# A change to a kernel

A Trainium2 kernel in raw Bass. Each change is traced through the code before it is run; then its result is given, and at the end why.

## The inputs

The reference program's inputs, by name, type and shape:

~~~text
x: float32 [8, 256, 256]
ctx_2048: float32 [8, 77, 512]
mask_BxS2_ik0: int32 [8, 77]
g_xattn: float32 [2]
g_ffn: float32 [2]
L0_xattn_b: float32 [1]
L0_ffn_gate_w: float32 [64, 256]
L0_ffn_gate_bias: float32 [64]
L0_ffn_Wg: float32 [64, 176, 256]
L0_ffn_Wu: float32 [64, 176, 256]
L0_ffn_Wd: float32 [64, 256, 176]
L0_ffn_Sg: float32 [352, 256]
L0_ffn_Su: float32 [352, 256]
L0_ffn_Sd: float32 [256, 352]
L1_xattn_w_qkv: float32 [768, 256]
L1_xattn_w_proj: float32 [256, 256]
L1_xattn_b_proj: float32 [256]
L1_ffn_norm_w: float32 [256]
L1_ffn_w1: float32 [1024, 256]
L1_ffn_w3: float32 [1024, 256]
L1_ffn_w2: float32 [256, 1024]
L1_ffn_gate_w: float32 [8, 256]
L1_ffn_a1: float32 [8, 16, 256]
L1_ffn_b1: float32 [8, 1024, 16]
L1_ffn_a3: float32 [8, 16, 256]
L1_ffn_b3: float32 [8, 1024, 16]
L1_ffn_a2: float32 [8, 16, 1024]
L1_ffn_b2: float32 [8, 256, 16]
~~~

## The kernel

This version passes the check below. Parts that the changes do not touch are left out, as marked.

~~~python
from contextlib import ExitStack
import concourse.bass as bass
from concourse import mybir
F32 = mybir.dt.float32
F32R = mybir.dt.float32r
BF16 = mybir.dt.bfloat16
FP16 = mybir.dt.float16
I32 = mybir.dt.int32
ALU = mybir.AluOpType
ACT = mybir.ActivationFunctionType
AX = mybir.AxisListType.X
P = 128
BATCH, SEQ, D = 8, 256, 256
# ... lines 14 to 22 left out
H1, DH1 = 16, 16
HP1 = H1 // 2
# ... lines 25 to 28 left out
ORDER = [4 * g + h for g in range(H1 // 4) for h in (0, 2, 1, 3)]
NG1 = H1 // HG1
# ... lines 31 to 72 left out
def after(eng, sem, count):
    if not (isinstance(count, int) and count <= 0):
        eng.wait_ge(sem, count)
def bass_flamingo(nc, A, out):
    with ExitStack() as ctx:
# ... lines 78 to 96 left out
        ident = sb("ident", [P, P])
# ... lines 98 to 165 left out
        with ExitStack() as region:
# ... lines 167 to 180 left out
            nmx = s("nmx", [P, TB * H1])
# ... lines 182 to 262 left out
        ps = ctx.enter_context(nc.psum_tensor("ps", [P, 8, 512], F32))
# ... lines 264 to 295 left out
        d_s, d_mx, d_exp, d_pt, d_eva, d_evd, d_pv, d_au, d_rec, d_rx, d_den, d_att, d_pr, d_x = (
            sem(n) for n in ("d_s", "d_mx", "d_exp", "d_pt", "d_eva", "d_evd", "d_pv", "d_au", "d_rec", "d_rx", "d_den", "d_att", "d_pr", "d_x"))
# ... lines 298 to 310 left out
        def pairs(eng, body, n=NT, ahead=2):
            body(0, 0, 0)
            body(1, 1, 0)
            with eng.Fori(1, (n - ahead) // 2) as i:
# ... lines 315 to 321 left out
        def blocks(eng, body, extra=1, load=None):
# ... lines 323 to 328 left out
            with eng.Fori(1, NBLK // BLOCKS - 1) as i:
# ... lines 330 to 333 left out
        def table(eng, row, first, n, low, high):
            _, values = nc.values_load_multi_w_load_instructions(
# ... lines 336 to 344 left out
        STEPS = TB * H1
# ... lines 346 to 348 left out
        U_K, U_Q, U_V, U_ROWS = 1, 2, 3, 4
# ... lines 350 to 358 left out
        def unit_needs(j):
            return -1 if j < U_K else U_K - 1 if j < U_ROWS else U_Q if rows_of(j)[0] else U_K
# ... lines 361 to 366 left out
        def rows_of(j):
            is_q = 1 - (j - U_ROWS) % 2
            return 1 - is_q if j >= UNITS - 2 else is_q, 2 * ((j - U_ROWS) // 2)
# ... lines 370 to 401 left out
        def batches(eng, body, ahead=1):
            body(0, 0, 0)
            with eng.Fori(0, (BATCH - ahead) // 2) as i:
# ... lines 405 to 421 left out
        def _(sp):
# ... lines 423 to 463 left out
            with sp.Fori(1, NT // 2) as i:
# ... lines 465 to 470 left out
            with sp.Fori(1, E0 // WSLOT) as i:
# ... lines 472 to 502 left out
            def load_values(b):
                if b >= 2:
                    sp.wait_ge(d_pv, H1 * (b - 1))
# ... lines 506 to 559 left out
        def _(pool):
            own = Chain(pool, pool_own)
            pool.memset(zero[:], 0.0).then_inc(const_ready, 1)
            own.step(pool.memset(ident[:], 0.0))
# ... lines 564 to 568 left out
            own.step(pool.affine_select(out=ident[:], in_=ident[:], compare_op=ALU.not_equal, fill=1.0, base=0,
# ... lines 570 to 613 left out
            with pool.Fori(1, FILL_AT // 2) as i:
# ... lines 615 to 626 left out
            with pool.Fori(FILL_AT // 2 + 1, FILLED_AT // 2 - 1) as i:
# ... lines 628 to 702 left out
            def context(b, r):
# ... lines 704 to 710 left out
                pool.tensor_tensor(ktmp[:], rows.bitcast(F32), klow[:].unsqueeze(2).broadcast_to([P, HP1, NKEY]), ALU.mult).then_inc(d_ck, 1)
# ... lines 712 to 718 left out
            def spread_rec(b, g):
# ... lines 720 to 722 left out
                pool.tensor_copy(recX[:], rec[:, g, :, :].rearrange("p h t -> p t h").unsqueeze(3).broadcast_to([P, TB, HG1, P // HG1])).then_inc(d_rx, 1)
# ... lines 724 to 781 left out
            def f_masks(b):
# ... lines 783 to 785 left out
                for kind in range(3):
                    pool.tensor_copy(maskS[:, kind, :, :].rearrange("p t (e r) -> p t e r", e=E1),
                                     selE[:, kind, tiles, :].unsqueeze(3).broadcast_to([P, TB, E1, R1]))
                pool.tensor_copy(maskS[:, 3, :, :], rho[:, tiles].unsqueeze(2).broadcast_to([P, TB, ER])).then_inc(f_low, 1)
# ... lines 790 to 815 left out
        def _(act):
# ... lines 817 to 915 left out
            def d_unit(b, r, j):
                act.wait_ge(d_p, UNITS * b + j + 1)
                bank, _ = unit_bank(b, j)
                two = ps[:, bank, :].rearrange("p (c n) -> p c n", c=DC)
# ... lines 920 to 923 left out
                elif j == U_V:
                    for e in range(2):
                        i = act.copy(v1[:, r, 1:3, :, 3 * e, :], ps[:, bank, :].rearrange("p (t h e d) -> p t h e d", t=TB, h=HP1, e=2)[:, :, :, e, :])
                elif j == U_Q:
                    i = act.activation(kqh[:, 1, :, :], two, ACT.Copy, scale=float(DH1) ** -0.5)
                else:
                    m, p = rows_of(j)
                    if m:
                        for h in range(2):
                            rows = slice(h * (P // 2), (h + 1) * (P // 2))
                            i = act.copy(qP[rows, p:p + 2, h, :], ps[rows, bank, :].rearrange("p (c n) -> p c n", c=DC))
# ... lines 935 to 942 left out
            def d_copy_pT(b, k):
                h, t = k // TB, k % TB
                act.wait_ge(d_pt, STEPS * b + k + 1)
                after(act, d_pv, H1 * b + h - 2 * HPV + 1)
                act.copy(pT[:, h % (2 * HPV), :, t * P:(t + 1) * P], ps[:, 5 + k % 2, 0:3 * P].rearrange("p (c n) -> p c n", c=3)).then_inc(d_eva, 1)
            def d_copy_group(b, g):
                act.wait_ge(d_pv, H1 * b + HG1 * (g + 1))
# ... lines 950 to 963 left out
                act.copy(lT[0][:, r, :, :, :], lF).then_inc(f_low, 1)
            def f_copy_half():
                act.wait_ge(f_half, 1)
                act.wait_ge(d_ck, CK * BATCH)
                act.copy(maskT[:, 0, 0:2, :], ps[:, HEAD_BANK, :].rearrange("p (k n) -> p k n", k=2)).then_inc(f_half, 1)
            def f_copy_rest():
                act.wait_ge(f_low, LOW_TURNED)
                act.copy(maskT[:, 0, 2:4, :], ps[:, HEAD_BANK, :].rearrange("p (k n) -> p k n", k=2)).then_inc(f_low, 1)
            def e_exp(tiles, phase):
                act.wait_ge(e_sel, SEL_STEPS * phase + SEL_LESS)
                act.activation(pr[:, tiles, :], pr[:, tiles, :], ACT.Exp).then_inc(e_sel, 1)
            def f_head(k):
                if k == SELECT_AT[0]:
                    e_exp(EARLY_E, 0)
                if k == HEAD_HIGH_AT:
                    act.wait_ge(d_p, UNITS * BATCH)
                    act.wait_ge(d_el, len(RESTS) * BATCH)
                    f_high_nT(0, 0, 0)
                if k == HEAD_HALF_AT + 1:
                    f_copy_half()
                if k == HEAD_TURN_AT + 1:
                    f_copy_rest()
                if k == HEAD_COPY_AT:
                    act.wait_ge(d_s, STEPS * (BATCH - 1))
                    f_high_lT(0, 0)
            def d_batch(b, r, i):
                for k in range(STEPS):
                    if n := at_step(b, k + AHEAD - 1):
                        d_softmax(*n)
                    if last_batch(b):
                        f_head(k)
                    for j, steps in enumerate(unit_at(b)):
                        if k == steps[-1] + 1 and not last_batch(b):
                            d_unit(b + 1, 1 - r, j)
                    if k % 2:
                        d_copy_pT(b, k)
                    if n := group_end(b, k, COPY_AT):
                        d_copy_group(*n)
            for j in range(UNITS):
                d_unit(0, 0, j)
            for k in range(AHEAD - 1):
                d_softmax(0, k)
            batches(act, d_batch)
            d_copy_group(BATCH - 1, NG1 - 1)
            def f_silu(b, f, second):
                n = chunk(b, f)
                act.wait_ge(f_d if second else f_h, n + 1)
                after(act, f_g2 if second else f_g1, n)
                act.activation(sl[:, int(second), :], ps[:, f % 4, 0:SEQ], ACT.Silu).then_inc(f_s2 if second else f_s1, 1)
            def f_high_g(b, f):
                n = chunk(b, f)
                act.wait_ge(f_g1, n + 1)
                act.wait_ge(f_g2, n + 1)
                after(act, f_dn, n - 1)
                act.copy(gT[0][:, f % 2, :, :], gg[:, f % 2, :, :]).then_inc(f_gh, 1)
                act.wait_ge(f_gs, n + 1)
                act.copy(gsT[0][:, f % 2, :], gsum[:, f % 2, :]).then_inc(f_gsh, 1)
            def f_batch(b, r, i):
                for f in range(FC1):
                    if f == LATE_EXP_AT and isinstance(b, int) and b == 0:
                        e_exp(LATE_E, 1)
                    if f == PREP_AT + 1 and not last_batch(b):
                        f_copy_masks(b + 1, 1 - r)
                    f_silu(b, f, False)
                    if f == LOW_AT + 1 and not last_batch(b):
                        f_high_lT(b + 1, 1 - r)
                    if n := chunk_back(b, f, 1):
                        f_silu(*n, True)
                        f_high_g(*n)
                    if f == OUT_AT and not last_batch(b):
                        f_high_nT(b + 1, 1 - r, i + r)
            batches(act, f_batch)
            f_silu(BATCH - 1, FC1 - 1, True)
            f_high_g(BATCH - 1, FC1 - 1)
        @block.tensor
        def _(pe):
            def mm(o, lhsT, rhs, start, stop, **kw):
                return pe.matmul(o, lhsT, rhs, start=start, stop=stop, **kw)
            def transpose_n(bank, r):
                for c in range(DC):
# ... lines 1044 to 1049 stand in the diff
                transpose_n(0, r).then_inc(a_t, 1)
            def a_scores(t, r, b):
                pe.wait_ge(a_nT, t + 1)
                after(pe, a_sub, t - 1)
                for c in range(DC):
                    last = mm(ps[:, 1 + 2 * r + c, 0:HC0 * NKEY], nT[:, r, c, :], kA[:, bass.ds(DC * b + c, 1), :], True, True)
                last.then_inc(a_s, 1)
            def a_step(t, r, i):
                pe.wait_ge(a_exp, t + 1)
                after(pe, a_pT, 2 * t)
                for h in range(H0):
                    last = pe.transpose(ps[0:NKEY, 5 + h // HC0, (h % HC0) * P:(h % HC0 + 1) * P], pA[:, r, h, :], ident[:])
                last.then_inc(a_pt, 1)
                if not (isinstance(t, int) and t + 2 >= NT):
                    a_scores(t + 2, r, i + 1)
                if not (isinstance(t, int) and t + 3 >= NT):
                    a_transpose(t + 3, 1 - r)
                after(pe, a_od, t)
                n = DH0 + 1
                for h in range(H0):
                    if h % HC0 == 0:
                        pe.wait_ge(a_pT, 2 * t + h // HC0 + 1)
                    last = mm(ps[:, 7, h * n:(h + 1) * n], pTA[:, h, :], vA[:, bass.ds(i, 1), h, :], True, True)
                last.then_inc(a_o, 1)
            a_transpose(0, 0)
            a_transpose(1, 1)
            pe.wait_ge(ld_k, 16 * HC0)
            a_scores(0, 0, 0)
            a_transpose(2, 0)
            a_scores(1, 1, 0)
            pe.wait_ge(ld_a, 16 * BATCH)
            pairs(pe, a_step, ahead=4)
            pe.wait_ge(ld_b, 32)
            pe.wait_ge(a_nT, NT)
            pe.wait_ge(a_sub, NT)
            def b_transpose(t):
                pe.wait_ge(b_n, t + 1)
                after(pe, b_nT, t - 1)
                for c in range(DC):
                    last = pe.transpose(ps[:, 3 * (t % 2), c * P:(c + 1) * P], nB[:, t, c * P:(c + 1) * P], ident[:])
                last.then_inc(b_t, 1)
            b_transpose(0)
            for t in range(NT):
                if t + 1 < NT:
                    b_transpose(t + 1)
                pe.wait_ge(b_nT, t + 1)
                after(pe, b_sig, t - 1)
                for c in range(DC):
                    last = mm(ps[:, 1 + t % 2, 0:E0], nT[:, t % 2, c, :], gw0[:, c, :], c == 0, c == DC - 1)
                last.then_inc(b_l, 1)
            pe.wait_ge(ld_sh, 32)
            pe.wait_ge(b_nT, NT)
            pe.wait_ge(b_sig, NT)
            pe.wait_ge(a_od, NT)
            pe.wait_ge(a_pT, 2 * NT)
            def transpose_rows(slot, bank, at=0):
                for c in range(DC):
                    last = pe.transpose(ps[:, bank, at + c * P:at + (c + 1) * P], xg[:, slot, c * P:(c + 1) * P], ident[:])
                return last
            def transpose_h(slot, bank, at=0):
                for c in range(2):
                    last = pe.transpose(ps[0:IC, bank, at + c * P:at + (c + 1) * P], hC[:, slot, c * IC:(c + 1) * IC], ident[:])
                return last
            def s_transpose(t, r, i):
                pe.wait_ge(s_x[r], 16 * (i + 1))
                after(pe, s_xT, t)
                transpose_rows(r, 0).then_inc(s_tx, 1)
            def s_down(t, r):
                after(pe, s_y, t)
                pe.wait_ge(s_hT, t + 1)
                for f in range(2):
                    for c in range(2):
                        last = mm(ps[:, 6, 0:D], hT[:, f, c, :], wdn[:, f, c, :], f == 0 and c == 0, f == 1 and c == 1)
                last.then_inc(c_dn, 1)
            def s_transpose_h(t):
                pe.wait_ge(s_h, 2 * t + 2)
                after(pe, s_hT, t)
                for f in range(2):
                    last = transpose_h(f, 4, 2 * P * f)
                last.then_inc(s_th, 1)
            def s_step(t, r, i):
                first = isinstance(t, int) and t == 0
                pe.wait_ge(s_xT, t + 1)
                for f in range(2):
                    after(pe, s_silu, 2 * t + f - 1)
                    after(pe, s_u, 2 * t + f - 1)
                    for c in range(DC):
                        last = mm(ps[:, 2 + f, 0:GU], xT[:, r, c, :], wgu[:, f, c, :], c == 0, c == DC - 1)
# ... lines 1138 to 1145 left out
            def places():
                pe.wait_ge(b_sel, 1)
                HT = NT // 2
                for g in range(2):
                    mm(ps[:, POS[g], :], triu[:], selb[:, g * HT:(g + 1) * HT, :], True, False)
                    mm(ps[:, POS[g], :], onesb[:], cselb[:, g * HT:(g + 1) * HT, :], False, True)
                mm(ps[:, 7, 0:E0], onesb[:], cselb[:, NT, :], True, True).then_inc(b_pos, 1)
            def block_rows():
                pe.wait_ge(b_eb, 1)
                for g in range(2):
                    n = min(P, NBLK - g * P)
                    last = mm(ps[0:1, 7, P * (g + 1):P * (g + 1) + n], eB[:, g:g + 1], ident[:, 0:n], True, True)
                last.then_inc(b_pos, 1)
            def onehots(t, r):
                for k in range(TOPK):
                    pe.wait_ge(b_oh, TOPK * t + k + 1)
                    if k == DVE_K:
                        pe.wait_ge(b_ohp, t + 1)
                    start = isinstance(t, int) and t == 0 and k == 0
                    stop = isinstance(t, int) and t == NT - 1 and k == TOPK - 1
                    mm(ps[:, POS[1], 0:NBLK], ohP[:, r, k, :], ohB[:, r, k, :], start, stop).then_inc(b_ohu, 1)
            s_transpose(0, 0, 0)
            s_step(0, 0, 0)
            s_step(1, 1, 0)
            with pe.Fori(1, PLACES_AT // 2) as i:
                for r in range(2):
                    s_step(2 * i + r, r, i)
            places()
            for t in range(PLACES_AT, FILL_AT):
                s_step(t, t % 2, t // 2)
            block_rows()
            def step_and_onehots(t, r, i):
                s_step(t, r, i)
                for s in range(2):
                    onehots(2 * t - 2 * FILL_AT + s, 2 * r + s)
            step_and_onehots(FILL_AT, 0, FILL_AT // 2)
            step_and_onehots(FILL_AT + 1, 1, FILL_AT // 2)
            with pe.Fori(FILL_AT // 2 + 1, FILLED_AT // 2 - 1) as i:
                for r in range(2):
                    step_and_onehots(2 * i + r, r, i)
            for t in range(FILLED_AT - 2, FILLED_AT):
                step_and_onehots(t, t % 2, t // 2)
            for t in range(FILLED_AT, NT):
                s_step(t, t % 2, t // 2)
            s_transpose_h(NT - 1)
            s_down(NT - 1, (NT - 1) % 2)
            pe.wait_ge(s_u, 2 * NT)
            pe.wait_ge(s_silu, 2 * NT)
            pe.wait_ge(s_hT, NT)
            pe.wait_ge(s_y, NT)
            pe.wait_ge(s_xT, NT)
            slots = {}
            def load_slot(j):
                if j < NRUN:
                    slots[j] = pe.value_load(slot_row[0:1, j:j + 1], min_val=NSH, max_val=NSH + WSLOT - 1)
            def c_transpose(b):
                if b == NRUN:
                    return
                pe.wait_ge(c_g[b % XS], 16 * (b // XS + 1))
                after(pe, c_xT, b - 1)
                transpose_rows(b % XS, b % 2).then_inc(c_tx, 1)
            def c_step(j):
                n = j
                if j < NRUN:
                    slot = slots[j]
                    pe.wait_ge(c_xT, j + 1)
                    after(pe, c_h, j - 1)
                    for c in range(DC):
                        last = mm(ps[:, 2 + n % 2, 0:GU], xT[:, n % 2, c, :], wgu[:, bass.ds(slot, 1), c, :], c == 0, c == DC - 1)
                    last.then_inc(c_gu, 1)
                    load_slot(j + 2)
                    c_transpose(j + 1)
                if j > 0:
                    s2 = (n - 1) % 2
                    slot = slots[j - 1]
                    pe.wait_ge(c_hT, j)
                    after(pe, c_y, j - 2)
                    for c in range(2):
                        last = mm(ps[:, 6 + s2, 0:D], hT[:, s2, c, :], wdn[:, bass.ds(slot, 1), c, :], c == 0, c == 1)
                    last.then_inc(c_dn, 1)
                if j < NRUN:
                    pe.wait_ge(c_h, j + 1)
                    after(pe, c_hT, j - 1)
                    transpose_h(n % 2, 4 + n % 2).then_inc(c_th, 1)
            pe.wait_ge(b_idx, 1)
            for j in range(2):
                load_slot(j)
            c_transpose(0)
            for j in range(NRUN + 1):
                c_step(j)
            pe.wait_ge(ld_d, 64)
            pe.wait_ge(c_xT, NRUN)
# ... lines 1238 to 1243 stand in the diff
                if last_unit in RESTS:
                    pe.wait_ge(d_el, len(RESTS) * b + RESTS.index(last_unit) + 1)
                if unit_needs(j) > last_unit:
                    pe.wait_ge(d_ea, UNITS * b + unit_needs(j) + 1)
                if j < U_K:
                    pe.wait_ge(d_n, TB * b + TB)
                    for r in range(TB):
                        for c in range(DC):
                            last = pe.transpose(ps[:, bank, (c * TB + r) * P:(c * TB + r + 1) * P], nS[:, r, c * P:(c + 1) * P], ident[:])
                elif j in (U_K, U_Q):
                    at = D if j == U_K else 0
                    for g in parts:
                        for c in range(DC):
                            last = mm(ps[:, bank, g * SEQ:(g + 1) * SEQ], wqkv[:, c, at + g * P:at + (g + 1) * P], nTD[:, c, :], c == 0, c == DC - 1)
                elif j == U_V:
                    for r in parts:
                        for c in range(DC):
                            last = mm(ps[:, bank, r * D:(r + 1) * D], nTD[:, c, r * P:(r + 1) * P], wqkv[:, c, 2 * D:3 * D], c == 0, c == DC - 1)
# ... lines 1262 to 1267 stand in the diff
                        p = p0 + e
                        o = ps[:, bank, e * SEQ:(e + 1) * SEQ]
                        mm(o, place[:, 2 - 2 * m, p % NPAR, :], kqh[:, m, p // NPAR, :], True, False)
                        last = mm(o, place[:, 3 - 2 * m, p % NPAR, :], kql[:, m, p // NPAR, :], False, True)
                if 1 in parts:
                    last.then_inc(d_p, 1)
            def d_scores(b, k, s):
                h, t = head_of(k), k % TB
                if k % (TB * 4) == 0:
                    pe.wait_ge(d_ea, UNITS * b + U_ROWS + 2 * (k // (TB * 4)) + 2)
                if k == 0:
                    pe.wait_ge(d_ck, CK * (b + 1))
                after(pe, d_exp, STEPS * b + last_in_bank(k) + 1)
                mm(ps[:, score_bank(k), 0:NKP], qP[:, h // 2, h % 2, t * P:(t + 1) * P], kM[:, s, h // 2, :], True, True).then_inc(d_s, 1)
            KEYS_AT = (0, NKEY, NKEY + P)
            def d_transpose(b, k):
                pe.wait_ge(d_exp, STEPS * b + k + 1)
                after(pe, d_eva if k % 2 else d_evd, H1 * b + k // 2)
                for c, at in enumerate(KEYS_AT):
                    last = pe.transpose(ps[:, 5 + k % 2, c * P:(c + 1) * P], pD[:, k % AHEAD, at:at + P], ident[:])
                last.then_inc(d_pt, 1)
            def d_values(b, h0, s, i):
                g = h0 // HG1
                if h0 == 0:
                    pe.wait_ge(d_cv[s], 32 * (i + 1))
                pe.wait_ge(d_eva, H1 * b + h0 + HPV)
                pe.wait_ge(d_evd, H1 * b + h0 + HPV)
                if h0 % HG1 == 0:
                    after(pe, d_au, NG1 * b + g)
                for c, rows in enumerate((NKEY, P, P)):
                    for n in range(h0, h0 + HPV):
                        h = ORDER[n]
                        at = 32 * (h // 2 % HQ)
                        last = mm(ps[at:at + 32, 4, 0:SEQ], v1[0:rows, s, c, h // 2, 2 * (h % 2):2 * (h % 2) + 2, :].rearrange("p a d -> p (a d)"), pT[0:rows, n % (2 * HPV), c, :],
                                  c == 0 and h % 2 == 0, c == 2 and h % 2 == 1, skip_group_check=True)
                        if c == 2:
                            last.then_inc(d_pv, 1)
            def d_sums(b, g):
                pe.wait_ge(d_rx, NG1 * b + g + 1)
                after(pe, d_att, NG1 * b + g)
                if g == E_SUMS and not (isinstance(b, int) and b == 0):
                    pe.wait_ge(e_in, E_STEPS * b)
                after(pe, d_x, TB * b)
                for t in range(TB):
                    last = pe.transpose(ps[:, 3, t * P:(t + 1) * P], recX[:, t, :, :].rearrange("p h n -> p (h n)"), ident[:])
                last.then_inc(d_den, 1)
            def d_project(b, t, part):
                if part == 0:
                    pe.wait_ge(d_att, NG1 * (b + 1))
                    after(pe, d_x, TB * b + t)
                for g in range(part * NG1 // 2, (part + 1) * NG1 // 2):
                    last = mm(ps[:, 3, D:2 * D], attN[:, g, t * P:(t + 1) * P], wproj[:, g, :], g == 0, g == NG1 - 1)
                if part:
                    last.then_inc(d_pr, 1)
            def e_turn(b, r):
                pe.wait_ge(e_in, E_STEPS * b + E_NORMED[1] if r == 0 else e_copied(b, 0))
                pe.wait_ge(d_x, TB * (b + 1))
                pe.wait_ge(d_att, NG1 * (b + 1) + E_SUMS)
                for c in range(DC):
                    last = pe.transpose(ps[:, 3, D + c * P:D + (c + 1) * P], nS[:, r, c * P:(c + 1) * P], ident[:])
                last.then_inc(e_in, 1)
            def e_logits(b, bank, at):
                pe.wait_ge(ld_e, 16 * 5)
                pe.wait_ge(e_in, e_copied(b, TB - 1))
                for r in range(TB):
                    for c in range(DC):
                        last = mm(ps[:, bank, at + r * E1:at + (r + 1) * E1], nTs[:, c, r * P:(r + 1) * P], ga13[:, c, 0:E1], c == 0, c == DC - 1)
                last.then_inc(e_in, 1)
            def head_masks(kind):
                for j in range(2):
                    for t in range(TB):
                        at = j * SEQ + t * P
                        last = pe.transpose(ps[:, HEAD_BANK, at:at + P], maskS[:, kind + j, t, :], ident[:])
                return last
            def f_head(k):
                if k == HEAD_HALF_AT:
                    pe.wait_ge(d_ea, UNITS * BATCH)
                    pe.wait_ge(d_el, len(RESTS) * BATCH)
                    pe.wait_ge(f_low, LOW_MASKS)
                    head_masks(0).then_inc(f_half, 1)
                if k == HEAD_TURN_AT:
                    pe.wait_ge(f_half, 2)
                    head_masks(2).then_inc(f_low, 1)
                if k == HEAD_RANKS_AT:
                    f_ranks(0, 0, HEAD_BANK)
            def f_ranks(b, r, bank):
                pe.wait_ge(f_low, LOW_STEPS * b + LOW_COPIED)
                for m in range(2):
                    for c in range(DC):
                        last = mm(ps[:, bank, m * SEQ:(m + 1) * SEQ], ga13[:, c, E1 + m * ER:E1 + (m + 1) * ER],
                                  nA[:, r, c, :], c == 0, c == DC - 1)
                last.then_inc(f_low, 1)
            def split_products(o, stationary, moving, start, stop, **kw):
                for n, (a, b) in enumerate(((0, 0), (0, 1), (1, 0))):
                    last = mm(o, stationary[a], moving[b], start and n == 0, stop and n == 2, **kw)
                return last
            def f_base(b, r, f, m):
                for c in range(DC):
                    split_products(ps[:, f % 4, m * SEQ:(m + 1) * SEQ], [w[:, m, c, f * P:(f + 1) * P] for w in w13],
                                   [n[:, r, c, :] for n in nTE], m == 0 and c == 0, False, skip_group_check=True)
            def d_batch(b, s, i):
# ... lines 1369 to 1374 stand in the diff
                        d_values(n[0], n[1] // TB + 1 - HPV, s if k >= VALUES_AFTER else 1 - s, i)
                    if n := group_end(b, k, DEN_AT):
                        d_sums(*n)
                    for t in range(TB):
                        if k in PROJ_AT[t] and not (isinstance(b, int) and b == 0):
                            d_project(b - 1, t, PROJ_AT[t].index(k))
                    for j, steps in enumerate(unit_at(b)):
                        if k in steps and not last_batch(b):
                            d_unit(b + 1, j, (steps.index(k),) if len(steps) > 1 else (0, 1))
                    if not (isinstance(b, int) and b == 0):
                        if k in E_TURN_AT:
                            e_turn(b - 1, E_TURN_AT.index(k))
                        if k == E_LOGITS_AT:
# ... lines 1388 to 1393 stand in the diff
            for k in range(AHEAD):
                d_scores(0, k, 0)
            batches(pe, d_batch)
            d_values(BATCH - 1, H1 - HPV, 1, 0)
            FIRST_BASES = 3
            def first_base(f):
                for m in range(2):
                    f_base(0, 0, f, m)
            pe.wait_ge(r_done, 12)
            pe.wait_ge(f_nT, NT_LOW)
            pe.wait_ge(d_exp, TB * H1 * BATCH)
            first_base(0)
            d_sums(BATCH - 1, NG1 - 1)
            first_base(1)
            d_project(BATCH - 1, 0, 0)
            d_project(BATCH - 1, 0, 1)
            pe.wait_ge(f_low, LOW_CHOSEN)
            first_base(2)
            d_project(BATCH - 1, 1, 0)
            d_project(BATCH - 1, 1, 1)
            pe.wait_ge(d_eva, H1 * BATCH)
            pe.wait_ge(d_evd, H1 * BATCH)
            pe.wait_ge(d_au, NG1 * BATCH)
            def late_turn():
                pe.wait_ge(e_in, E_STEPS * (BATCH - 1) + E_NORMED[1])
                for r in range(TB):
                    for c in range(DC):
                        last = pe.transpose(ps[:, 6, r * D + c * P:r * D + (c + 1) * P], nS[:, r, c * P:(c + 1) * P], ident[:])
                    last.then_inc(e_in, 1)
            def f_masks(b):
                if isinstance(b, int) and b == 1:
                    pe.wait_ge(e_in, E_STEPS * BATCH)
                pe.wait_ge(f_low, LOW_STEPS * b + LOW_MASKS)
                for kind in range(4):
                    for t in range(TB):
                        at = (kind % 2) * SEQ + t * P
                        last = pe.transpose(ps[:, 6 + kind // 2, at:at + P], maskS[:, kind, t, :], ident[:])
                last.then_inc(f_low, 1)
            def f_low_rank(r, f, m, which):
                return split_products(ps[:, f % 4, m * SEQ:(m + 1) * SEQ], [w[:, m, f * P:(f + 1) * P] for w in b13],
                                      [n[:, r, which, m, :] for n in lT], False, True, skip_group_check=True)
            def f_first(b, r, f, with_base=True):
                for m in range(2):
                    if with_base:
                        if m == 0:
                            f_free(b, f)
                        f_base(b, r, f, m)
                    if f == 0 and m == 0:
                        pe.wait_ge(f_low, LOW_STEPS * b + LOW_LOW)
                    last = f_low_rank(r, f, m, 0)
                last.then_inc(f_h, 1)
            def f_free(b, f):
                if f == 0:
                    pe.wait_ge(f_nT, NT_STEPS * b + NT_LOW)
                if f == 3 and isinstance(b, int) and b == 0:
                    pe.wait_ge(d_x, NT)
                after(pe, f_g2, chunk(b, f) - 3)
            def f_second(b, r, f):
                pe.wait_ge(f_g1, chunk(b, f) + 1)
                for m in range(2):
                    last = f_low_rank(r, f, m, 1)
                last.then_inc(f_d, 1)
            def f_down(b, f):
                pe.wait_ge(f_gl, chunk(b, f) + 1)
                if f == 0:
                    after(pe, f_out, OUT_STEPS * b)
                split_products(ps[:, 5, :], [w[:, f, 0:ER] for w in aw2],
                               [g[:, f % 2, :, :].rearrange("p j n -> p (j n)") for g in gT], f == 0, f == FC1 - 1)
                pe.wait_ge(f_gsl, chunk(b, f) + 1)
                if f == 0:
                    after(pe, f_y, TB * b)
                for t in range(TB):
                    last = split_products(ps[:, 4, t * D:(t + 1) * D], [g[:, f % 2, t * P:(t + 1) * P] for g in gsT],
                                          [w[:, f, ER:ER + D] for w in aw2], f == 0 and t == 0, False, skip_group_check=True)
                last.then_inc(f_dn, 1)
            def f_low_out(b):
                pe.wait_ge(f_out, OUT_STEPS * b + OUT_ADDED)
                for t in range(TB):
                    last = mm(ps[:, 4, t * D:(t + 1) * D], um[:, 0, t * P:(t + 1) * P], b2T[:], False, True, skip_group_check=True)
                last.then_inc(f_out, 1)
# ... lines 1474 to 1497 left out
        def _(dve):
# ... lines 1499 to 1548 left out
            def a_less_max(t, r, b):
# ... lines 1550 to 1552 left out
                sub.link(dve.tensor_tensor(sA[:, r, :, :].rearrange("p (c h) k -> p c h k", c=DC),
                                           ps[:, 1 + 2 * r:3 + 2 * r, 0:HC0 * NKEY].rearrange("p c (h k) -> p c h k", h=HC0),
                                           bias0[:, bass.ds(b, 1), :].unsqueeze(2).broadcast_to([P, DC, HC0, NKEY]), ALU.add))
                sub.link(dve.tensor_reduce(mxA[:, r, :], sA[:, r, :, :], AX, ALU.max))
                dve.tensor_tensor(sA[:, r, :, :], sA[:, r, :, :], mxA[:, r, :].unsqueeze(2).broadcast_to([P, H0, NKEY]),
                                  ALU.subtract).then_inc(a_sub, 1)
            def a_step(t, r, i):
# ... lines 1560 to 1571 left out
                dve.tensor_tensor(oA[:], o[:, :, 0:DH0], recA[:].unsqueeze(2).broadcast_to([P, H0, DH0]), ALU.mult).then_inc(a_od, 1)
# ... lines 1573 to 1578 left out
                own.step(dve.scalar_tensor_tensor(out=x[:, bass.ds(t, 1), :], in0=oA[:].rearrange("p h d -> p (h d)").unsqueeze(1),
# ... lines 1580 to 1602 left out
            def ranks(vals, nt, n, gt, eq, tri, rk, chain=own):
                other = vals.unsqueeze(2).broadcast_to([P, nt, n, n])
                this = vals.unsqueeze(3).broadcast_to([P, nt, n, n])
# ... lines 1606 to 1609 left out
                chain.link(dve.tensor_tensor(e3, e3, tri[:].rearrange("p i j -> p (i j)").unsqueeze(1).broadcast_to([P, nt, n * n]), ALU.mult))
                chain.link(dve.tensor_tensor(gt, gt, eq, ALU.add))
                chain.link(dve.tensor_reduce(rk, gt, AX, ALU.add))
            def choose(tiles):
# ... lines 1614 to 1618 left out
                def of_group(a):
                    return a.unsqueeze(2).broadcast_to([P, nt * NG, GE])
                own.link(dve.tensor_tensor(sfc_.rearrange("p (t g) e -> p t (g e)", t=nt), scores[:, tiles, :],
                                           gb0[:].unsqueeze(1).broadcast_to([P, nt, E0]), ALU.add))
# ... lines 1623 to 1651 left out
                dve.tensor_tensor(rw_, rw_, ssum_.unsqueeze(2).broadcast_to([P, nt, E0]), ALU.mult).then_inc(b_rw, 1)
# ... lines 1653 to 1678 left out
            for g, bank in enumerate((1, 5)):
                own.step(dve.tensor_tensor(key[:, g * HT:(g + 1) * HT, :], ps[:, bank, :].rearrange("p (t e) -> p t e", e=E0),
                                           off[:].unsqueeze(1).broadcast_to([P, HT, E0]), ALU.add))
# ... lines 1682 to 1713 left out
            with dve.Fori(1, NT // OHS) as i:
# ... lines 1715 to 1761 left out
            def e_copy(b, r, bank, at):
# ... lines 1763 to 1765 left out
                dve.tensor_tensor(nTs[:, :, r * P:(r + 1) * P], ps[:, bank, at:at + D].rearrange("p (c n) -> p c n", c=DC),
                                  nwP[:].unsqueeze(2).broadcast_to([P, DC, P]), ALU.mult).then_inc(e_in, 1)
            def e_take(b, bank, at):
                dve.wait_ge(e_in, E_STEPS * b + E_LOGITS)
                dve.tensor_copy(lg[:, TB * b:TB * (b + 1), :], ps[:, bank, at:at + TB * E1].rearrange("p (t e) -> p t e", t=TB)).then_inc(e_in, 1)
            def select(tiles, phase, gt, eq, part):
# ... lines 1772 to 1776 left out
                def of_tile(a):
                    return a.unsqueeze(2).broadcast_to([P, nt, E1])
# ... lines 1779 to 1788 left out
                other = pr_.unsqueeze(2).broadcast_to([P, nt, E1, E1])
                this = pr_.unsqueeze(3).broadcast_to([P, nt, E1, E1])
# ... lines 1791 to 1794 left out
                if part == 4:
                    dve.wait_ge(const_ready, 4)
                    e3 = eq_.rearrange("p (t i) j -> p t (i j)", t=nt)
                    norms.link(dve.tensor_tensor(e3, e3, triE[:].rearrange("p i j -> p (i j)").unsqueeze(1).broadcast_to([P, nt, E1 * E1]), ALU.mult))
# ... lines 1799 to 1860 left out
            def d_copy_pT(b, k):
                h, t = k // TB, k % TB
                dve.wait_ge(d_pt, STEPS * b + k + 1)
                after(dve, d_pv, H1 * b + h - 2 * HPV + 1)
                dve.tensor_copy(pT[:, h % (2 * HPV), :, t * P:(t + 1) * P], ps[:, 5 + k % 2, 0:3 * P].rearrange("p (c n) -> p c n", c=3)).then_inc(d_evd, 1)
# ... lines 1866 to 1905 left out
            def f_low_in(b, r, bank):
                dve.wait_ge(f_low, LOW_STEPS * b + LOW_RANKS)
                both = ps[:, bank, :].rearrange("p (m n) -> p m n", m=2)
                for which, kind in enumerate((0, 2)):
                    last = dve.tensor_tensor(lF[:, which, :, :], both, maskT[:, r, kind, None, :].broadcast_to([P, 2, SEQ]), ALU.mult)
# ... lines 1911 to 2101 left out
~~~

## The check

Each version is built for the chip and then run in the instruction-level simulator with its race detector on. The run must end, and the outputs must be finite and agree with the reference within bounds. A version can fail by a data race, a semaphore race, a deadlock, NaN or inf, wrong values, a read of memory that it has not written, or a refusal by the build. The simulator fills memory that was never written with NaN and refuses most reads of bytes that still belong to an earlier tile.

## Change 1, to the kernel above

~~~diff
--- before.py
+++ after.py
@@ -1044,6 +1044,10 @@
                     last = pe.transpose(ps[:, bank, c * P:(c + 1) * P], nS[:, r, c * P:(c + 1) * P], ident[:])
                 return last
             pe.wait_ge(const_ready, 2)
+            two_idents = ident[:].unsqueeze(1).broadcast_to([P, 2, P])
+            def keep_busy(unused, n):
+                for _ in range(n):
+                    mm(unused, ident[:], two_idents, True, True)
             def a_transpose(t, r):
                 pe.wait_ge(a_n, t + 1)
                 after(pe, a_nT, t)
@@ -1238,6 +1242,7 @@
             pe.wait_ge(c_h, NRUN)
             pe.wait_ge(c_hT, NRUN)
             pe.wait_ge(c_y, NRUN)
+            UNUSED_D = ps[:, 3, D:2 * D]
             def d_unit(b, j, parts=(0, 1)):
                 bank, last_unit = unit_bank(b, j)
                 after(pe, d_ea, UNITS * b + last_unit + 1)
@@ -1262,6 +1267,8 @@
                 else:
                     m, p0 = rows_of(j)
                     if isinstance(b, int) and b == 0:
+                        if j == U_ROWS:
+                            keep_busy(UNUSED_D, 10)
                         pe.wait_ge(r_done, 2)
                         pe.wait_ge(d_el, 1 + m)
                     for e in range(2):
@@ -1369,6 +1376,8 @@
                 for k in range(STEPS):
                     if n := at_step(b, k + AHEAD):
                         d_scores(*n, s if k + AHEAD < STEPS else 1 - s)
+                    if isinstance(b, int) and b == 0:
+                        keep_busy(UNUSED_D, 1)
                     d_transpose(b, k)
                     n = at_step(b, k - VALUES_AFTER)
                     if n and (n[1] + 1) % (TB * HPV) == 0:
@@ -1388,6 +1397,8 @@
                             e_logits(b - 1, 3, D)
                     if last_batch(b):
                         f_head(k)
+            with pe.Fori(0, 16) as i:
+                keep_busy(UNUSED_D, 8)
             pe.wait_ge(d_zero, ZERO_PIECES + 1)
             for j in range(UNITS):
                 d_unit(0, j)
~~~

### Trace

1. The hunks, in order.
   - Hunk 1: adds `two_idents`, a [128, 2, 128] broadcast of `ident`, and `keep_busy(unused, n)`, which issues n matmuls with start and stop both True.
   - Hunk 2: `UNUSED_D = ps[:, 3, D:2 * D]`, which is PSUM bank 3, columns 256 to 511, all 128 partitions.
   - Hunk 3: ten of these matmuls in `d_unit(0, U_ROWS)`, before the `r_done` wait.
   - Hunk 4: one per step k of `d_batch` when b is the integer 0, between `d_scores` and `d_transpose`.
   - Hunk 5: `pe.Fori(0, 16)` with 8 matmuls per trip, 128 in all, before the `d_zero` wait. No semaphore is added anywhere.

2. Operands. The stationary operand is `ident`, [128,128]. The moving operand has 2*128 = 256 columns, and the output has 256 fp32 columns, 1 KiB inside one 2 KiB bank. A 3-D moving operand with a flat output already stands in `mm(ps[:, POS[g], :], triu[:], selb[:, g * HT:(g + 1) * HT, :], True, False)`. A source may repeat through a zero step after dim 0. TensorE reads SBUF and writes PSUM, so engine and memory are legal.

3. Is `ident` written first? The pool memsets it and runs `affine_select` on it. PE has `pe.wait_ge(const_ready, 2)` just before the new names, and earlier transposes read the same tile. The wait closes the question for every later PE use.

4. Hunk 5: is bank 3 free after stage c? `c_step(j)` writes `ps[:, 2 + n % 2, 0:GU]`, so odd j uses bank 3. The reader side is covered by `pe.wait_ge(c_h, NRUN)`, which stands before `UNUSED_D`. Banks 6 and 7 do not matter here. The loop has 16 trips, writes the same bytes and carries no increments. TensorE matmuls start and complete in program order, so these writes are ordered among themselves. No fault is visible at this place.

5. Hunk 3: ten matmuls at j = U_ROWS = 4. Units 0 to 3 were issued earlier into banks given by `unit_bank(b, j)`, whose body is left out. Whether a unit of batch 0 sits in bank 3 cannot be decided here, and this step supports no fault.

6. Hunk 4: who uses bank 3 during batch 0? `d_project` is guarded by `not (isinstance(b, int) and b == 0)`, as are `e_turn` and `e_logits`. Columns 256 to 511 therefore hold no live data in batch 0, which fits the name. But `d_sums(0, g)` runs in batch 0, through `if n := group_end(b, k, DEN_AT): d_sums(*n)`. It transposes into `ps[:, 3, t * P:(t + 1) * P]`, columns 0 to 255 of the same bank, and increments `d_den`. Another engine must then read those columns, since TensorE cannot read PSUM; the wait `after(pe, d_att, NG1 * b + g)` before the next overwrite marks that read's completion.

7. Do start flags lose data? `first_mm` clears bits over the bank but no data. The sums are finished transposes, and no accumulation group is open in bank 3 in batch 0. Their values survive, so wrong values by overwriting is closed.

8. Is the evacuation of bank 3 ordered with the next `keep_busy`? Suppose group 0's sums are issued at step k.
   - The rest of step k is batch-1 units; then step k+1 issues `d_scores`, then `keep_busy(UNUSED_D, 1)`.
   - `d_scores` may wait for `d_exp`, `d_ea` or `d_ck`. `keep_busy` waits for nothing.
   - The first `d_att` wait, for group 1, is `after(pe, d_att, 1)` in the next `d_sums`. H1 = 16 heads with TB steps each are split into NG1 groups, so several steps pass, each with one new bank-3 write.
   - `d_exp` waits concern softmax steps that read a score bank. The printed lines do not make them imply that the read behind `d_att` is finished.
   The new write can run while the evacuation reads columns 0 to 255.

9. Do disjoint columns make it safe? The Trainium skill's PSUM page says that a TensorE write and a ScalarE or VectorE read in one bank and 32-partition quadrant collide even at disjoint columns, and that guarding must be by bank and quadrant. Both accesses span all quadrants. The surrounding code guards the whole bank: `d_sums` waits `d_x`, though the projection uses the other half; `d_project` part 0 waits `d_att, NG1 * (b + 1)`; `e_turn` waits both. The new matmul has no such guard.

10. Middle and last trips. After each further `d_sums(0, g)` the next step repeats the exposure. At the final group, batch 1 may issue `d_sums(0, NG1 - 1)`; there `keep_busy` is absent. The earlier groups of batch 0 suffice. No wait was added or removed, so counts and progress are unchanged and a deadlock is closed.

11. Forecast. Operands, initialization, stage-c reuse and semaphore counts hold. The leading fault is the unguarded write to bank 3 in `d_batch(0, ...)` against the read of the denominators behind `d_att`: a PSUM bank conflict. The hidden unit banks and intermediate waits of the reading engine leave some doubt. The detector should report a data race.

Verdict before the run: it fails with a data race (chance of passing: 14 in 100).

### Result

The version failed with a data race.

~~~text
PsumBankConflict: PSUM bank conflict (core 0): DVE READ(ps) and the earlier PE WRITE(ps) both use PSUM bank 3, partitions 0-31, and nothing orders them: the earlier instruction is PE instruction #2607 and engine DVE is only synchronized with PE instructions through #2606.
Prior Instruction I-18312 :  PE Matmult out=[dt.float32@ps_set+1792:[[4096, 128], [1, 256]]] in=[dt.float32@ident_set:[[128, 128], [0, 2], [1, 128]], dt.float32@ident_set:[[128, 128], [1, 128]]] start_tensor_calc=True stop_tensor_calc=True tile_size=(128, 128) tile_position=(0, 0) 
Current Instruction I-23533 : DVE TensorTensor wait:S[d_den]>=1 out=[dt.float32@attN_set:[[512, 128], [1, 256]]] in=[dt.float32@attU_set:[[256, 128], [1, 256]], dt.float32@ps_set+1536:[[4096, 128], [1, 256]]] op=AluOpType.mult  update:S[d_att]++1
~~~

## Trying a fix

Step 8 found it: PE #2607 is the `keep_busy` write at `ps_set+1792`; DVE's `d_den` read at `ps_set+1536` knows PE only through #2606. A repair needs a guarded bank; `d_transpose`'s evacuation wait supplies one, whereas an earlier `d_att` wait could deadlock.

~~~diff
--- before.py
+++ after.py
@@ -1378,5 +1378,6 @@
                         d_scores(*n, s if k + AHEAD < STEPS else 1 - s)
                     if isinstance(b, int) and b == 0:
-                        keep_busy(UNUSED_D, 1)
+                        after(pe, d_eva if k % 2 else d_evd, k // 2)
+                        keep_busy(UNUSED_D if k < 2 else ps[:, 5 + k % 2, 0:2 * P], 1)
                     d_transpose(b, k)
                     n = at_step(b, k - VALUES_AFTER)
~~~

From step 2 the extra matmul writes the bank that `d_transpose` overwrites next, after the wait for that bank's previous copy. `d_transpose` already waits for this count, and no PE work stands between, so no new deadlock arises. Steps 0 and 1 keep bank 3 before any sums. The remaining risk is the left-out `unit_bank` or `score_bank` using bank 5 or 6 during batch 0, which seems unlikely. Chance of passing: 88 in 100.

The patched version passed the check.

The pass confirms that the named pair is gone; the patched version was not run on a chip. The patch cures the fault: from step 2 the filler waits for the copy out of bank 5 or 6, then `d_transpose` overwrites it. It gives up filling during that wait. The remark that an earlier `d_att` wait could deadlock, "before any sums" and "seems unlikely" rest on left-out lines. Hunks 3 and 5 were not tested alone.

## Why change 1 failed

The Trainium skill's PSUM page decides: a TensorE write and a VectorE read in one bank and quadrant collide even at disjoint columns. Before the change, the printed guards on `d_att` and `d_x` kept later PE writes to bank 3 behind the reads that these two count. By that page a chip would be harmed too when the accesses overlap: `PSUM_COLLISION` and mostly wrong data for the reader. Not run on a chip.

The trace in hindsight. The forecast was right. Steps 8 and 9 decided it: no wait on `d_att` before the new write, and disjoint columns give no protection. The message confirms the hidden reader that step 6 inferred, and settles step 8's doubt whether other waits imply that read before the write it names, PE #2607: they do not. Step 6's "hold no live data" rested on the left-out `unit_bank` and `score_bank`. Step 10's repeats after further groups appear to be false: the message's 512-element row of `attN` suggests just two groups of 256 columns, and the call `d_sums(BATCH - 1, NG1 - 1)` after `batches(pe, d_batch)` suggests that a batch's last group is issued after its own steps, so only group 0 falls in batch 0. The left-out `group_end` would settle it. Step 5 left the unit banks open. The patched version passed with the writes of hunks 3 and 5 still in bank 3, so the check found no conflict there.

To carry over. When filler matmuls are added into spare columns of a PSUM bank, check that every other engine's access to that bank and quadrant, read or write, is ordered before or after the filler, not only accesses to the columns written.
